# Counting-sort rank step: running per-bucket counts move to one segmented scan over a transposed layout, with the within-tile rank instructions issued back to back

A Trainium2 kernel in raw Bass, reviewed for correctness before it was run.

## The reference

~~~python
import numpy as np
import jax
import jax.numpy as jnp
def _softmax(x, axis=-1):
    return jax.nn.softmax(x, axis=axis)
def _gelu(x):
    return jax.nn.gelu(x, approximate=True)
def _silu(x):
    return jax.nn.silu(x)
def _sigmoid(x):
    return jax.nn.sigmoid(x)
def _layernorm(x, axis=-1, eps=1e-05):
    m = jnp.mean(x, axis=axis, keepdims=True)
    v = jnp.var(x, axis=axis, keepdims=True)
    return (x - m) / jnp.sqrt(v + eps)
def _scatter_add(tgt, idx, src, axis=0):
    return tgt.at[idx].add(src)
def _segment_sum(src, seg, n):
    return jax.ops.segment_sum(src, seg, n)
kernel_name = 'mk_gnn_resnorm_d2_gnn_r8_799a5f'
def setup_inputs(seed: int=0):
    np.random.seed(seed)
    _w = jnp.asarray
    def _rec_inputs():
        import jax
        import jax.numpy as jnp
        _gk = jax.random.key(seed)
        x = -0.0007083 + 1.001 * jax.random.normal(jax.random.fold_in(_gk, 1), (6250, 48), jnp.float32)
        src = jax.random.randint(jax.random.fold_in(_gk, 2), (200000,), 0, 6250, jnp.int32)
        dst = jnp.minimum((6250 * jax.random.uniform(jax.random.fold_in(_gk, 3), (200000,)) ** 2.0).astype(jnp.int32), 49999)
        _o = jnp.argsort(dst, stable=True)
        src = src[_o]
        dst = dst[_o]
        edge_attr_40 = jax.random.uniform(jax.random.fold_in(_gk, 12), (200000, 40), jnp.float32, 0.0, 1)
        edge_weight = jax.random.uniform(jax.random.fold_in(_gk, 14), (200000,), jnp.float32, 0.0, 7.99999)
        node_type_119 = jax.random.randint(jax.random.fold_in(_gk, 15), (6250,), 0, 119, jnp.int32)
        node_vec = jax.random.uniform(jax.random.fold_in(_gk, 16), (6250,), jnp.float32, 0.0, 3.99996)
        return (x, src, dst, edge_attr_40, edge_weight, node_type_119, node_vec)
    x, src, dst, edge_attr_40, edge_weight, node_type_119, node_vec = _rec_inputs()
    def _L0_gnn_setup():
        import jax, jax.numpy as jnp
        import numpy as np
        N = 6250
        E = 150000
        H = 48
        RBF = 40
        L = 4
        NELEM = 119
        G = 32
        CUT = 6.0
        def _ln(x, g, b):
            m = x.mean(-1, keepdims=True)
            v = ((x - m) ** 2).mean(-1, keepdims=True)
            return (x - m) * jax.lax.rsqrt(v + 1e-05) * g + b
        key = jax.random.key(seed)
        k = jax.random.split(key, 16)
        s = 0.1
        return {'h': jax.random.normal(k[0], (N, H), jnp.float32), 'edge_index': jax.random.randint(k[1], (2, E), 0, N), 'edge_attr': jax.random.uniform(k[2], (E, RBF), dtype=jnp.float32), 'distances': jax.random.uniform(k[3], (E,), dtype=jnp.float32) * 8.0, 'atom_z': jax.random.randint(k[4], (N,), 0, NELEM), 'node_mult': jax.random.uniform(k[5], (N,), dtype=jnp.float32) * 3.0 + 1.0, 'batch': jnp.sort(jax.random.randint(k[6], (N,), 0, 64)), 'Wq': jax.random.normal(k[7], (L, H, H), jnp.float32) * s, 'gq': jnp.ones((L, H), jnp.float32), 'bq': jnp.zeros((L, H), jnp.float32), 'Wk': jax.random.normal(k[8], (L, H, H), jnp.float32) * s, 'gk': jnp.ones((L, H), jnp.float32), 'bk': jnp.zeros((L, H), jnp.float32), 'Wm': jax.random.normal(k[9], (L, H, H), jnp.float32) * s, 'Wu': jax.random.normal(k[10], (L, 2 * H, H), jnp.float32) * s, 'go': jnp.ones((L, H), jnp.float32), 'bo': jnp.zeros((L, H), jnp.float32), 'F1W': jax.random.normal(k[11], (RBF, H), jnp.float32) * s, 'F1b': jnp.zeros((H,), jnp.float32), 'F2W': jax.random.normal(k[12], (H, H), jnp.float32) * s, 'F2b': jnp.zeros((H,), jnp.float32), 'gn': jnp.ones((H,), jnp.float32), 'bn': jnp.zeros((H,), jnp.float32), 'emb': jax.random.normal(k[13], (NELEM, G), jnp.float32) * 0.01, 'adapt': jax.random.normal(k[14], (G, G), jnp.float32) * 0.01}
    _L0_gnn_all = _L0_gnn_setup()
    _L0_gnn_in = {k: v for k, v in _L0_gnn_all.items() if k in ('Wq', 'gq', 'bq', 'Wk', 'gk', 'bk', 'Wm', 'Wu', 'go', 'bo', 'F1W', 'F1b', 'F2W', 'F2b', 'gn', 'bn', 'emb', 'adapt')}
    del _L0_gnn_all
    def _L1_gnn_setup():
        import jax, jax.numpy as jnp
        import numpy as np
        key = jax.random.key(seed)
        k1, k2 = jax.random.split(key)
        N, C, E = (12500, 48, 200000)
        label_mat = jax.random.uniform(k1, (N, C), dtype=jnp.float32)
        edge_index = jax.random.randint(k2, (2, E), 0, N, dtype=jnp.int64)
        return {'label_mat': label_mat, 'edge_index': edge_index, 'num_nodes': N}
    _L1_gnn_all = _L1_gnn_setup()
    _L1_gnn_in = {k: v for k, v in _L1_gnn_all.items() if k in ()}
    del _L1_gnn_all
    return {'x': x, 'src': src, 'dst': dst, 'edge_attr_40': edge_attr_40, 'edge_weight': edge_weight, 'node_type_119': node_type_119, 'node_vec': node_vec, 'L0_gnn_Wq': _L0_gnn_in['Wq'], 'L0_gnn_gq': _L0_gnn_in['gq'], 'L0_gnn_bq': _L0_gnn_in['bq'], 'L0_gnn_Wk': _L0_gnn_in['Wk'], 'L0_gnn_gk': _L0_gnn_in['gk'], 'L0_gnn_bk': _L0_gnn_in['bk'], 'L0_gnn_Wm': _L0_gnn_in['Wm'], 'L0_gnn_Wu': _L0_gnn_in['Wu'], 'L0_gnn_go': _L0_gnn_in['go'], 'L0_gnn_bo': _L0_gnn_in['bo'], 'L0_gnn_F1W': _L0_gnn_in['F1W'], 'L0_gnn_F1b': _L0_gnn_in['F1b'], 'L0_gnn_F2W': _L0_gnn_in['F2W'], 'L0_gnn_F2b': _L0_gnn_in['F2b'], 'L0_gnn_gn': _L0_gnn_in['gn'], 'L0_gnn_bn': _L0_gnn_in['bn'], 'L0_gnn_emb': _L0_gnn_in['emb'], 'L0_gnn_adapt': _L0_gnn_in['adapt']}
def reference(x, src, dst, edge_attr_40, edge_weight, node_type_119, node_vec, L0_gnn_Wq, L0_gnn_gq, L0_gnn_bq, L0_gnn_Wk, L0_gnn_gk, L0_gnn_bk, L0_gnn_Wm, L0_gnn_Wu, L0_gnn_go, L0_gnn_bo, L0_gnn_F1W, L0_gnn_F1b, L0_gnn_F2W, L0_gnn_F2b, L0_gnn_gn, L0_gnn_bn, L0_gnn_emb, L0_gnn_adapt):
    import jax
    import jax.numpy as jnp
    def _L0_gnn_ref(h, edge_index, edge_attr, distances, atom_z, node_mult, batch, Wq, gq, bq, Wk, gk, bk, Wm, Wu, go, bo, F1W, F1b, F2W, F2b, gn, bn, emb, adapt):
        import jax, jax.numpy as jnp
        import numpy as np
        N = 6250
        E = 150000
        H = 48
        RBF = 40
        L = 4
        NELEM = 119
        G = 32
        CUT = 6.0
        def _ln(x, g, b):
            m = x.mean(-1, keepdims=True)
            v = ((x - m) ** 2).mean(-1, keepdims=True)
            return (x - m) * jax.lax.rsqrt(v + 1e-05) * g + b
        src, dst = (edge_index[0], edge_index[1])
        gate = jax.nn.silu(edge_attr @ F1W + F1b) @ F2W + F2b
        ei = emb[atom_z[src]]
        ej = emb[atom_z[dst]]
        gate = gate + (ei * (ej @ adapt)).sum(-1, keepdims=True)
        cw = jnp.where(distances < CUT, 0.5 * (jnp.cos(jnp.pi * distances / CUT) + 1.0), 0.0)
        mj = node_mult[dst]
        msg = gate * h[dst] * (cw * mj)[:, None]
        agg = jax.ops.segment_sum(msg, src, num_segments=N)
        tot = jnp.clip(jax.ops.segment_sum(mj, src, num_segments=N), 1e-08, None)
        h = _ln(h + agg / tot[:, None], gn, bn)
        logm = jnp.log(jnp.clip(node_mult, 1.0, None))
        for i in range(L):
            Q = _ln(h @ Wq[i], gq[i], bq[i])
            K = _ln(h @ Wk[i], gk[i], bk[i])
            qi = Q[src]
            kj = K[dst]
            score = (qi * kj).sum(-1) + 0.1 * (edge_attr * qi[:, :RBF]).sum(-1) + logm[dst]
            smax = jax.ops.segment_max(score, src, num_segments=N)
            es = jnp.exp(jnp.minimum(score - smax[src], 20.0))
            denom = jax.ops.segment_sum(es, src, num_segments=N)
            alpha = es / (denom[src] + 1e-10)
            m = h[dst] @ Wm[i]
            aggi = jax.ops.segment_sum(alpha[:, None] * m, src, num_segments=N)
            z = jnp.concatenate([h, aggi], axis=-1) @ Wu[i]
            z = jnp.where(z > 0, z, 0.01 * z)
            h = _ln(h + z, go[i], bo[i])
        return h
    def _L1_gnn_ref(label_mat, edge_index, num_nodes):
        import jax, jax.numpy as jnp
        import numpy as np
        row, col = (edge_index[0], edge_index[1])
        self_loop = jnp.arange(num_nodes, dtype=row.dtype)
        row = jnp.concatenate([row, self_loop])
        col = jnp.concatenate([col, self_loop])
        ones = jnp.ones_like(row, dtype=label_mat.dtype)
        deg = jax.ops.segment_sum(ones, row, num_segments=num_nodes)
        deg_inv_sqrt = jnp.where(deg > 0, jax.lax.rsqrt(deg), 0.0)
        norm = deg_inv_sqrt[row] * deg_inv_sqrt[col]
        msgs = label_mat[row] * norm[:, None]
        out = jax.ops.segment_sum(msgs, col, num_segments=num_nodes)
        return out
    edge_index = jnp.stack([src, dst])
    batch0 = jnp.zeros((6250,), jnp.int32)
    x = _layernorm(x + _L0_gnn_ref(x, edge_index, edge_attr_40, edge_weight, node_type_119, node_vec, batch0, L0_gnn_Wq, L0_gnn_gq, L0_gnn_bq, L0_gnn_Wk, L0_gnn_gk, L0_gnn_bk, L0_gnn_Wm, L0_gnn_Wu, L0_gnn_go, L0_gnn_bo, L0_gnn_F1W, L0_gnn_F1b, L0_gnn_F2W, L0_gnn_F2b, L0_gnn_gn, L0_gnn_bn, L0_gnn_emb, L0_gnn_adapt), axis=-1)
    x = _layernorm(x + _L1_gnn_ref(x, edge_index, 6250), axis=-1)
    return x
_drawn_inputs = setup_inputs
def setup_inputs(seed=0):
    import zlib
    import numpy as np
    out = dict(_drawn_inputs(seed))
    spreads = {'L0_gnn_gq': (1.0, 0.2),
     'L0_gnn_bq': (0.0, 0.1),
     'L0_gnn_gk': (1.0, 0.2),
     'L0_gnn_bk': (0.0, 2.0),
     'L0_gnn_go': (1.0, 0.2),
     'L0_gnn_bo': (0.0, 0.1),
     'L0_gnn_F1b': (0.0, 2.0),
     'L0_gnn_F2b': (0.0, 0.468),
     'L0_gnn_gn': (1.0, 0.2),
     'L0_gnn_bn': (0.0, 0.1)}
    factors = {'L0_gnn_emb': 64.0, 'L0_gnn_adapt': 64.0}
    for name, (base, spread) in spreads.items():
        noise = np.random.default_rng([zlib.crc32(name.encode()), seed]).standard_normal(out[name].shape)
        drawn = base * np.exp(spread * noise) if base else spread * noise
        out[name] = jnp.asarray(drawn.astype(out[name].dtype))
    for name, factor in factors.items():
        out[name] = (out[name] * factor).astype(out[name].dtype)
    return out
~~~

## The kernel before

This version passed the check below.

Parts that the change does not touch are left out, as marked.

~~~python
from contextlib import ExitStack
import concourse.bass as bass
from concourse import mybir
F32 = mybir.dt.float32
I32 = mybir.dt.int32
BF16 = mybir.dt.bfloat16
ALU = mybir.AluOpType
ACT = mybir.ActivationFunctionType
AX = mybir.AxisListType.X
P = 128
N = 6250
E = 200000
H = 48
RBF = 40
L = 4
GF = 32
NELEM = 119
NB = (N + P) // P
NN = NB * P
T = 1568
S = P * T
TC = 28
PAIRS = T // TC // 2
ROW = 44
C_CW, C_DST, C_SRC = 40, 41, 42
ST = 50
ZROW = S + P
RT = 8
RPAIRS = T // RT // 2
RQ = 4
RLOOPS = T // RT // RQ
HC = 112
OFF = 64
BIG = 1e30
CUT = 6.0
PI = 3.14159265358979
class Chain:
    def __init__(self, eng, sem, base=0):
        self.eng, self.sem, self.base, self.k = eng, sem, base, 0
    def link(self, ins):
        self.k += 1
        ins.then_inc(self.sem, 1)
        self.eng.wait_ge(self.sem, self.base + self.k)
    def end(self, ins):
        self.k += 1
        ins.then_inc(self.sem, 1)
    def last(self, per):
        assert self.k == per, (self.k, per)
def flat(ap):
    return ap.rearrange("p a b -> p (a b)")
def build(nc, a):
    root = ExitStack()
    with root:
        def sb(name, shape, dt=F32, ctx=root):
            return ctx.enter_context(nc.sbuf_tensor(name, shape, dt))
        def sem(name, ctx=root):
            return ctx.enter_context(nc.semaphore(name))
# ... lines 58 to 63 left out
        def two(name, ctx=root):
            return [sem(f"{name}{h}", ctx) for h in range(2)]
        bank = [root.enter_context(nc.psum_tensor(f"bank{i}", [P, 512], F32)) for i in range(8)]
        edges = nc.dram_tensor("edges_by_src", (S, ROW), F32, kind="Internal").ap()
        bydst = nc.dram_tensor("edges_by_dst", (S, 2), I32, kind="Internal").ap()
        fill = nc.dram_tensor("fill_rows", (S + NN, H), F32, kind="Internal").ap()
        state = nc.dram_tensor("state_rows", (S + P + 1, ST), F32, kind="Internal").ap()
        nodes = nc.dram_tensor("node_rows", (NN, 2 * H), F32, kind="Internal").ap()
        elems = nc.dram_tensor("element_rows", (NELEM, 2 * GF), F32, kind="Internal").ap()
# ... lines 73 to 79 left out
        iota_b = sb("iota_b", [P, P], BF16)
        count = [sb(f"count{k}", [P, NB]) for k in range(2)]
        first_i = sb("first_i", [P, NB], I32)
        last_i = [sb(f"last_i{k}", [P, NB], I32) for k in range(2)]
# ... lines 84 to 87 left out
        with ExitStack() as ctx:
# ... lines 89 to 92 left out
            def _(pool):
                nc.gpsimd.iota(iota_i[:, :], [[1, P]], base=0, channel_multiplier=0).then_inc(iota_done, 1)
                nc.gpsimd.iota(pidx_i[:, :], [[0, 1]], base=0, channel_multiplier=1).then_inc(iota_done, 1)
            @block.vector
            def _(dve):
# ... lines 98 to 107 left out
        def sort(key):
            tag = "sd"[key]
            keys_in = a["dst_cols" if key else "src_cols"]
            other_in = a["src_cols" if key else "dst_cols"]
            with ExitStack() as sems_ctx, ExitStack() as clear_ctx, ExitStack() as ctx:
                def s_(name, shape, dt=F32):
                    return sb(f"{name}_{tag}", shape, dt, ctx)
                used = []
                def m_(name):
                    used.append(sem(f"{name}_{tag}", sems_ctx))
                    return used[-1]
                def mm_(name, k=2):
                    return [m_(f"{name}{h}") for h in range(k)]
                key_i = s_("key_i", [P, T], I32)
                oth_i = s_("oth_i", [P, T], I32)
                key_f = s_("key_f", [P, T])
                part_i = s_("part_i", [P, T], I32)
                lo_b = s_("lo_b", [P, T + RT], BF16)
                hi_b = s_("hi_b", [P, T + RT], BF16)
                w_all = s_("w_all", [P, T])
                w_tmp = s_("w_tmp", [P, T])
                half_pi = s_("half_pi", [P, 1])
                lo1 = [s_(f"lo1_{h}", [P, RT, P], BF16) for h in range(2)]
                hi1 = [s_(f"hi1_{h}", [P, RT, NB], BF16) for h in range(2)]
                lo1T = [s_(f"lo1T_{h}", [P, RT * P]) for h in range(2)]
                keyrow = [s_(f"keyrow_{h}", [P, RT * P], I32) for h in range(2)]
                seen = s_("seen", [P, RT + 1, NB])
                prod = s_("prod", [P, RT, NB])
                junk = s_("junk", [P, P])
                within = s_("within", [P, RT])
                base = s_("base", [P, RT])
                pos = [s_(f"pos_{q}", [P, RT], I32) for q in range(RQ)]
                rows = [s_(f"rows_{q}", [P, RT, ROW if key == 0 else 2], F32 if key == 0 else I32)
                        for q in range(RQ)]
                tot = s_("tot", [P, NB])
                incl = s_("incl", [P, NB])
                tmp = s_("tmp", [P, NB])
                mask = s_("mask", [P, NB])
                if key == 1:
                    pairs = s_("pairs", [P, T, 2], I32)
                    falls = s_("falls", [P, 1])
                    unsorted_i = s_("unsorted_i", [P, 1], I32)
                clear_ctx.callback(cleared, used)
                loaded, prep, chain = m_("loaded"), m_("prep"), m_("chain")
                hist_in, hist_out = mm_("hist_in"), m_("hist_out")
                hot, hist, prefix = mm_("hot"), mm_("tile_counts"), m_("prefix")
                seen_ok, got = mm_("seen_ok"), mm_("got")
                turned, turned_sb = mm_("turned"), mm_("turned_sb")
                row_dma, key_dma = mm_("row_dma", RQ), mm_("key_dma")
                sent = [sem(f"sent_{tag}{q}") for q in range(RQ)]
                keys_used, pos_ok = mm_("keys_used"), mm_("pos_ok", RQ)
                payload, rows_free = mm_("payload", RQ), mm_("rows_free", RQ)
                go, rank_chain = m_("go"), m_("rank_chain")
                sine, wchain = m_("sine"), m_("wchain")
                next_in, paired, falls_in = m_("next_in"), m_("paired"), m_("falls_in")
                next_free, order_chain = m_("next_free"), m_("order_chain")
                pairs_out = m_("pairs_out")
                tile_counts = [bank[0], bank[1]]
                got_ps = [bank[2], bank[3]]
                turn_ps = [bank[4], bank[5]]
                hist_ps = bank[6]
                tot_ps = bank[7]
                ea_v = a["edge_attr"].rearrange("(p t) f -> p t f", p=P)
                def one_hot(h, c0):
                    nc.vector.tensor_tensor(
                        lo1[h][:, :, :], iota_b[:, :].unsqueeze(1).broadcast_to([P, RT, P]),
                        lo_b[:, bass.ds(c0, RT)].unsqueeze(2).broadcast_to([P, RT, P]), ALU.is_equal)
                    nc.vector.tensor_tensor(
                        hi1[h][:, :, :], iota_b[:, 0:NB].unsqueeze(1).broadcast_to([P, RT, NB]),
                        hi_b[:, bass.ds(c0, RT)].unsqueeze(2).broadcast_to([P, RT, NB]), ALU.is_equal
                    ).then_inc(hist_in[h], 1)
                def check_order():
                    with nc.Block() as block:
                        @block.sync
                        def _(sp):
# ... lines 183 to 185 left out
                            last_row = (P - 1) * T
                            sp.wait_ge(next_free, 1)
                            sp.dma_start(part_i[0:P - 1, :],
                                         line[1:1 + last_row].rearrange("(p t) -> p t", t=T)).then_inc(next_in, 16)
# ... lines 190 to 201 left out
                        def _(pe):
                            pe.wait_ge(falls_in, 1)
                            nc.tensor.matmul(tile_counts[0][:, 0:1], ones[:, :], falls[:, :], start=True, stop=True
                                             ).then_inc(falls_in, 1)
                        @block.vector
                        def _(dve):
                            c = Chain(dve, order_chain)
                            nc.vector.memset(part_i[:, :], NN).then_inc(next_free, 1)
                            dve.wait_ge(loaded, 32)
                            dve.wait_ge(next_in, 32)
                            c.link(nc.vector.tensor_tensor(w_all[:, :], part_i[:, :], key_i[:, :], ALU.is_lt))
                            nc.vector.tensor_reduce(falls[:, :], w_all[:, :], AX, ALU.add).then_inc(falls_in, 1)
                            dve.wait_ge(falls_in, 2)
                            c.link(nc.vector.tensor_copy(unsorted_i[:, :], tile_counts[0][:, 0:1]))
                def histogram():
                    with nc.Block() as block:
                        histogram_block(block)
                def histogram_block(block):
                    if key == 0:
                        @block.sync
                        def _(sp):
# ... lines 223 to 248 left out
                    def _(pe):
                        pe.wait_ge(prep, 1)
                        nc.tensor.matmul(hist_ps[:, 0:NB], lo1[0][:, 0, :], hi1[0][:, 0, :], start=True, stop=False,
                                         skip_group_check=True).then_inc(hist_out, 1)
                        with pe.Fori(0, RPAIRS) as i:
                            for h in range(2):
                                pe.wait_ge(hist_in[h], i + 1)
                                for j in range(RT):
                                    ins = nc.tensor.matmul(hist_ps[:, 0:NB], lo1[h][:, j, :], hi1[h][:, j, :],
                                                           start=False, stop=False, skip_group_check=True)
                                ins.then_inc(hot[h], 1)
                        pe.wait_ge(prep, 2)
                        nc.tensor.matmul(hist_ps[:, 0:NB], lo1[0][:, 0, :], hi1[0][:, 0, :], start=False, stop=True,
                                         skip_group_check=True).then_inc(hist_out, 1)
                        pe.wait_ge(prep, 3)
                        nc.tensor.matmul(tot_ps[:, 0:NB], ones[:, :], count[key][:, :], start=True, stop=True)
                        nc.tensor.matmul(tot_ps[:, 64:64 + NB], after[:, :], count[key][:, :], start=True,
                                         stop=True).then_inc(prefix, 1)
                    @block.vector
                    def _(dve):
# ... lines 269 to 272 left out
                        c.link(nc.vector.memset(hi_b[:, T:T + RT], 0.0))
                        c.link(nc.vector.memset(lo1[0][:, 0, :], 0.0))
                        nc.vector.memset(hi1[0][:, 0, :], 0.0).then_inc(prep, 1)
                        dve.wait_ge(prep, 1)
                        if key == 0:
                            dve.wait_ge(loaded, 48)
                            w.link(nc.vector.tensor_single_scalar(w_all[:, :], w_tmp[:, :], 0.5 / CUT, ALU.mult))
# ... lines 280 to 293 left out
                        c.link(nc.vector.tensor_copy(hi_b[:, 0:T], part_i[:, :]))
                        dve.wait_ge(hist_out, 1)
                        for h in range(2):
                            nc.vector.sem_inc(hot[h], 1)
                        with dve.Fori(0, RPAIRS) as i:
                            for h in range(2):
                                dve.wait_ge(hot[h], i + 1)
                                one_hot(h, (2 * i + h) * RT)
                        if key == 0:
                            dve.wait_ge(sine, 1)
                            w.link(nc.vector.tensor_scalar(w_all[:, :], w_all[:, :], 0.5, 0.5, ALU.mult, ALU.add))
                            w.link(nc.vector.tensor_tensor(w_all[:, :], w_all[:, :], w_tmp[:, :], ALU.mult))
                        for h in range(2):
                            dve.wait_ge(hot[h], RPAIRS + 1)
                        c.link(nc.vector.memset(lo1[0][:, 0, :], 0.0))
                        nc.vector.memset(hi1[0][:, 0, :], 0.0).then_inc(prep, 1)
                        dve.wait_ge(hist_out, 2)
                        nc.vector.tensor_copy(count[key][:, :], hist_ps[:, 0:NB]).then_inc(prep, 1)
                        dve.wait_ge(prep, 3)
                        dve.wait_ge(prefix, 1)
                        c.link(nc.vector.tensor_copy(tot[:, :], tot_ps[:, 0:NB]))
                        c.link(nc.vector.tensor_tensor_scan(incl[:, :], ones[:, 0:NB], tot[:, :], 0.0,
                                                            ALU.mult, ALU.add))
                        c.link(nc.vector.tensor_tensor(incl[:, :], incl[:, :], tot[:, :], ALU.subtract))
                        c.link(nc.vector.tensor_tensor(seen[:, RT, :], incl[:, :], tot_ps[:, 64:64 + NB], ALU.add))
                        c.link(nc.vector.tensor_single_scalar(mask[:, :], count[key][:, :], 0.0, ALU.is_gt))
                        c.link(nc.vector.tensor_tensor(tmp[:, :], seen[:, RT, :], count[key][:, :], ALU.add))
                        c.link(nc.vector.tensor_single_scalar(tmp[:, :], tmp[:, :], -1.0 - ZROW, ALU.add))
                        c.link(nc.vector.tensor_tensor(tmp[:, :], tmp[:, :], mask[:, :], ALU.mult))
                        c.link(nc.vector.tensor_single_scalar(tmp[:, :], tmp[:, :], float(ZROW), ALU.add))
                        if key == 0:
                            c.link(nc.vector.tensor_copy(last_i[0][:, :], tmp[:, :]))
                            c.link(nc.vector.tensor_scalar(incl[:, :], iota_f[:, 0:NB], float(P), pidx[:, 0:1],
                                                           ALU.mult, ALU.add))
                            c.link(nc.vector.tensor_single_scalar(incl[:, :], incl[:, :], float(S), ALU.add))
                            c.link(nc.vector.tensor_tensor(tmp[:, :], seen[:, RT, :], incl[:, :], ALU.subtract))
                            c.link(nc.vector.tensor_tensor(tmp[:, :], tmp[:, :], mask[:, :], ALU.mult))
                            c.link(nc.vector.tensor_tensor(tmp[:, :], tmp[:, :], incl[:, :], ALU.add))
                            c.link(nc.vector.tensor_copy(first_i[:, :], tmp[:, :]))
                def rank():
                    with nc.Block() as block:
                        rank_block(block)
                def rank_block(block):
                    @block.sync
                    def _(sp):
                        krow = a["dst_rows" if key else "src_rows"]
                        def load(i, q):
                            k = RQ * i + q
                            sp.dma_start(keyrow[q % 2][:, :],
                                         krow[:, bass.ds(k * (RT * P), RT * P)].broadcast_to([P, RT * P])
                                         ).then_inc(key_dma[q % 2], 16)
                            if key == 0:
                                sp.dma_start(rows[q][:, :, 0:RBF], ea_v[:, bass.ds(k * RT, RT), :]
                                             ).then_inc(row_dma[q], 16)
                        for q in range(RQ):
                            nc.sync.sem_inc(rows_free[q], 1)
                            if q >= 2:
                                sp.wait_ge(keys_used[q % 2], q // 2)
                            load(0, q)
                        with sp.Fori(1, RLOOPS) as i:
                            for q in range(RQ):
                                sp.wait_ge(sent[q], 16 * RT * i)
                                nc.sync.sem_inc(rows_free[q], 1)
                                sp.wait_ge(keys_used[q % 2], (RQ // 2) * i + q // 2)
                                load(i, q)
                        for q in range(RQ):
                            sp.wait_ge(sent[q], 16 * RT * RLOOPS)
                    @block.scalar
                    def _(act):
                        with act.Fori(0, RLOOPS) as i:
                            for q in range(RQ):
                                h, n = q % 2, (RQ // 2) * i + q // 2 + 1
                                c0 = (RQ * i + q) * RT
                                act.wait_ge(turned[h], n)
                                nc.scalar.copy(lo1T[h][:, :], bank_bf(turn_ps[h])).then_inc(turned_sb[h], 1)
                                act.wait_ge(rows_free[q], i + 1)
                                if key == 0:
                                    act.wait_ge(row_dma[q], 16 * i + 16)
                                    nc.scalar.copy(rows[q][:, :, C_CW], w_all[:, bass.ds(c0, RT)])
# ... lines 373 to 378 left out
                                    nc.scalar.copy(rows[q][:, :, 1], key_i[:, bass.ds(c0, RT)]
                                                   ).then_inc(payload[q], 1)
                    @block.gpsimd
                    def _(pool):
                        out = edges if key == 0 else bydst
                        with pool.Fori(0, RLOOPS) as i:
                            for q in range(RQ):
                                pool.wait_ge(pos_ok[q], i + 1)
                                pool.wait_ge(payload[q], i + 1)
                                nc.gpsimd.sem_inc(go, 1)
                                for j in range(RT):
                                    nc.gpsimd.indirect_dma_start(
                                        out=out[:, :],
                                        out_offset=bass.IndirectOffsetOnAxis(ap=pos[q][:, j:j + 1], axis=0),
                                        in_=rows[q][:, j, :], in_offset=None).then_inc(sent[q], 16)
                    @block.tensor
                    def _(pe):
                        with pe.Fori(0, RLOOPS) as i:
                            for q in range(RQ):
                                h, n = q % 2, (RQ // 2) * i + q // 2 + 1
                                pe.wait_ge(hist_in[h], RPAIRS + n)
                                for j in range(RT):
                                    nc.tensor.transpose(bank_bf(turn_ps[h])[:, j * P:(j + 1) * P], lo1[h][:, j, :],
                                                        ident_b[:, :])
                                nc.tensor.matmul(tile_counts[h][:, 0:NB], lo1[h][:, 0, :], hi1[h][:, 0, :],
                                                 start=True, stop=True).then_inc(turned[h], 1)
                                for j in range(1, RT):
                                    ins = nc.tensor.matmul(tile_counts[h][:, j * NB:(j + 1) * NB], lo1[h][:, j, :],
                                                           hi1[h][:, j, :], start=True, stop=True)
                                ins.then_inc(hist[h], 1)
                                pe.wait_ge(turned_sb[h], n)
                                pe.wait_ge(seen_ok[h], n)
                                for j in range(RT):
                                    ins = nc.tensor.matmul(got_ps[h][:, j * NB:(j + 1) * NB],
                                                           lo1T[h][:, j * P:(j + 1) * P], seen[:, j, :],
                                                           start=True, stop=True)
                                ins.then_inc(got[h], 1)
                    @block.vector
                    def _(dve):
                        one_hot(0, 0)
                        per = RQ * (1 + 2 * (RT - 1) + 3)
                        with dve.Fori(0, RLOOPS) as i:
                            c = Chain(dve, rank_chain, per * i)
                            for q in range(RQ):
                                h, n = q % 2, (RQ // 2) * i + q // 2 + 1
                                k = RQ * i + q
                                dve.wait_ge(hist[h], n)
                                dve.wait_ge(key_dma[h], 16 * n)
                                c.link(nc.vector.tensor_copy(seen[:, 0, :], seen[:, RT, :]))
                                for j in range(RT):
                                    add = nc.vector.tensor_tensor(seen[:, j + 1, :], seen[:, j, :],
                                                                  tile_counts[h][:, j * NB:(j + 1) * NB], ALU.add)
                                    add.then_inc(seen_ok[h] if j == RT - 1 else rank_chain, 1)
                                    nc.vector.scalar_tensor_tensor(
                                        junk[:, :], keyrow[h][:, j * P:(j + 1) * P],
                                        key_f[:, bass.ds(k * RT + j, 1)],
                                        before[:, :], ALU.is_equal, ALU.mult, accum_out=within[:, j:j + 1]
                                    ).then_inc(keys_used[h] if j == RT - 1 else rank_chain, 1)
                                    if j == RT - 1:
                                        dve.wait_ge(seen_ok[h], n)
                                        dve.wait_ge(keys_used[h], n)
                                    else:
                                        c.k += 2
                                        dve.wait_ge(rank_chain, c.base + c.k)
                                one_hot(1 - h, (k + 1) * RT)
                                dve.wait_ge(got[h], n)
                                c.link(nc.vector.tensor_tensor(
                                    prod[:, :, :], got_ps[h][:, 0:RT * NB].rearrange("p (j n) -> p j n", j=RT),
                                    hi1[h][:, :, :], ALU.mult))
                                c.link(nc.vector.tensor_reduce(base[:, :], prod[:, :, :], AX, ALU.add))
                                c.link(nc.vector.tensor_tensor(base[:, :], base[:, :], within[:, :], ALU.add))
                                dve.wait_ge(rows_free[q], i + 1)
                                nc.vector.tensor_copy(pos[q][:, :], base[:, :]).then_inc(pos_ok[q], 1)
                            c.last(per)
                if key == 0:
                    histogram()
                    rank()
                else:
                    check_order()
                    with nc.If(nc.values_load(unsorted_i[0:1, 0:1], min_val=0, max_val=S) > 0):
                        histogram()
                        rank()
        def bank_bf(b):
            return b[:, :].bitcast(BF16)
        sort(0)
        sort(1)
        passes(nc, a, root, sb, sem, two, bank, (edges, bydst, fill, state, nodes, elems),
               (iota_f, iota_b, pidx, ident, ones, after, count, first_i, last_i))
NGRP = (NB + 3) // 4
GATE_BANK = 10
def pass_sems(two, sem):
    names = ("row_landed", "fill_landed", "so_stored", "rows_used", "g_used", "qi_ready",
             "prod_done", "s_ready", "coef_ready", "v_done", "so_ready", "flags_ready", "cf_ready")
    d = {n: two(n) for n in names}
    for kind in ("init", "layer", "nbr"):
        d["g_landed", kind] = two(f"g_landed_{kind}")
        d["chain", kind] = sem(f"pass_chain_{kind}")
    return d
def passes(nc, a, root, sb, sem, two, bank, tabs, cst):
    edges, bydst, fill, state, nodes, elems = tabs
    iota_f, iota_b, pidx, ident, ones, after, count, first_i, last_i = cst
    qnodes = nc.dram_tensor("source_rows", (NN, H), F32, kind="Internal").ap()
    NCH = T // TC
    srcf = sb("srcf", [P, T])
    same = sb("same", [P, T])
    logm = sb("logm", [P, T])
    hc = sb("hc", [P, NB, HC])
    GW = 2 * TC * 2 * H
    arena = sb("arena", [P, 2 * GW])
    g_all = arena[:, 0:GW].rearrange("p (a t f) -> p a t f", a=2, t=TC)
# ... lines 489 to 542 left out
    PS = pass_sems(two, sem)
# ... lines 544 to 552 left out
    HALF = TC // 2
    dst_parts = ns[:, :, :].rearrange("p n f -> p (n f)")[:, 0:T].bitcast(BF16)
    dst_lo, dst_hi = dst_parts[:, 0:T], dst_parts[:, T:2 * T]
    hot_rows = [flat(ce[e][:, :, :]).bitcast(BF16) for e in range(2)]
    dst_lo1 = [r[:, 0:HALF * P].rearrange("p (t f) -> p t f", f=P) for r in hot_rows]
    dst_hi1 = [r[:, HALF * P:HALF * (P + NB)].rearrange("p (t f) -> p t f", f=NB) for r in hot_rows]
    dst_hot, dst_used, dst_done = two("dst_hot"), two("dst_used"), sem("dst_done")
    def root_site(name):
        return sem(f"var_{name}"), sem(f"std_{name}")
    qn = xv48
    nrow = sq_all[:, 0:NB * 2 * H].rearrange("p (n f) -> p n f", f=2 * H)
# ... lines 564 to 667 left out
    def publish_sems(kind):
        return [sem(f"{n}_{kind}") for n in ("table", "scattered", "began")]
    publish("init", 0, qn, ((slice(0, 2 * H), nrow),), publish_sems("init"))
    def edge_pass(kind, run):
# ... lines 672 to 679 left out
        with ExitStack() as ctx:
# ... lines 681 to 844 left out
            def _(dve):
                if kind == "init":
                    nc.vector.sem_inc(gate_read, 1)
                    dve.wait_ge(dst_done, 1)
                    for e in range(2):
                        nc.vector.sem_inc(dst_used[e], 1)
                per = {"init": 22, "layer": 30, "nbr": 4}[kind]
                with dve.Fori(0, PAIRS) as i:
                    c = Chain(dve, m["chain", kind], (run * PAIRS + i) * per)
                    for h in range(2):
                        n = done * PAIRS + i + 1
# ... lines 856 to 884 left out
                        if kind != "nbr":
                            dve.wait_ge(m["qi_ready"][h], n + 1)
                            dve.wait_ge(m["cf_ready"][h], n)
                            c.link(nc.vector.tensor_copy(qi[h][:, :, 0], qc[:, :]))
                            c.link(nc.vector.tensor_tensor_scan(flat(qi[h][:, :, :]), flat(cf[h][:, 0:H, :]),
                                                                flat(qi[h][:, :, :]), 0.0, ALU.mult, ALU.add))
                            c.link(nc.vector.tensor_copy(qc[:, :], qi[h][:, :, TC]))
                        if kind == "layer":
# ... lines 893 to 906 left out
                            c.link(nc.vector.tensor_tensor(d1[h][:, :], mx[h][:, 0:TC], mx[h][:, 1:TC + 1],
                                                           ALU.subtract))
                            c.link(nc.vector.scalar_tensor_tensor(d1[h][:, :], d1[h][:, :], 0.0, pen[:, :],
                                                                  ALU.min, ALU.add))
                            c.link(nc.vector.tensor_tensor(d2[h][:, :], sc[h][:, :], mx[h][:, 1:TC + 1],
                                                           ALU.subtract))
                            nc.vector.tensor_single_scalar(d2[h][:, :], d2[h][:, :], 20.0, ALU.min
                                                           ).then_inc(m["s_ready"][h], 1)
# ... lines 915 to 953 left out
                        dve.wait_ge(m["g_used"][h], n + 1)
                        nc.vector.tensor_tensor_scan(flat(v[h][:, 0:w, :]), flat(coef[h][:, 0:w, :]),
                                                     flat(v[h][:, 0:w, :]), 0.0, ALU.mult, ALU.add
                                                     ).then_inc(m["v_done"][h], 1)
                        dve.wait_ge(m["v_done"][h], n)
# ... lines 959 to 961 left out
                        else:
                            c.link(nc.vector.tensor_copy(vc[:, 0:w], v[h][:, 0:w, TC]))
                    c.last(per)
                if kind == "init":
                    for e in range(2):
                        dve.wait_ge(dst_used[e], 2 * PAIRS + 1)
                    nc.vector.memset(dst_hi1[0][:, 0, :], 0.0).then_inc(dst_done, 1)
    GQ = TC // 4
# ... lines 970 to 972 left out
    def crossings(tag):
        with ExitStack() as ctx:
# ... lines 975 to 983 left out
            def _(pe):
                if tag == "init":
                    pe.wait_ge(dst_done, 4)
                    nc.tensor.matmul(bank[1][:, 0:NB], ones[:, :], count[1][:, :], start=True, stop=True)
                    nc.tensor.matmul(bank[2][:, 0:NB], after[:, :], count[1][:, :], start=True, stop=True
                                     ).then_inc(dst_done, 1)
                pe.wait_ge(wanted, 2)
# ... lines 991 to 993 left out
            def _(dve):
# ... lines 995 to 997 left out
                if tag == "init":
                    c.link(nc.vector.tensor_single_scalar(logm[:, :], logm[:, :], 1.0, ALU.max))
                    nc.vector.tensor_copy(count[1][:, :], bank[6][:, 0:NB]).then_inc(dst_done, 1)
                    for h in range(2):
                        c.link(nc.vector.memset(ce[h][:, :, 0], 0.0))
                    dve.wait_ge(dst_done, 5)
                    tot, incl, tmp, mask = (x2[:, o * NB:(o + 1) * NB] for o in range(4))
                    c.link(nc.vector.tensor_copy(tot, bank[1][:, 0:NB]))
                    c.link(nc.vector.tensor_tensor_scan(incl, ones[:, 0:NB], tot, 0.0, ALU.mult, ALU.add))
                    c.link(nc.vector.tensor_tensor(incl, incl, tot, ALU.subtract))
                    c.link(nc.vector.tensor_tensor(tmp, incl, bank[2][:, 0:NB], ALU.add))
                    c.link(nc.vector.tensor_single_scalar(mask, count[1][:, :], 0.0, ALU.is_gt))
                    c.link(nc.vector.tensor_tensor(tmp, tmp, count[1][:, :], ALU.add))
                    c.link(nc.vector.tensor_single_scalar(tmp, tmp, -1.0 - ZROW, ALU.add))
                    c.link(nc.vector.tensor_tensor(tmp, tmp, mask, ALU.mult))
                    c.link(nc.vector.tensor_single_scalar(tmp, tmp, float(ZROW), ALU.add))
                    c.link(nc.vector.tensor_copy(last_i[1][:, :], tmp))
                dve.wait_ge(shifted, 16)
                dve.wait_ge(wanted, 1)
# ... lines 1017 to 1019 left out
                dve.wait_ge(wanted, 2)
                junk = sq_all[:, 0:T]
                c.link(nc.vector.tensor_scalar(junk, srcf[:, :], srcf[:, 0:1], None, ALU.is_equal))
                c.link(nc.vector.tensor_reduce(nrun[:, :], junk, AX, ALU.add))
                c.link(nc.vector.tensor_scalar(fix_f[:, :], pidx[:, :], float(T - 1), -1.0 - S, ALU.mult, ALU.add))
                c.link(nc.vector.tensor_tensor(fix_f[:, :], fix_f[:, :], nrun[:, :], ALU.add))
# ... lines 1026 to 1037 left out
    GB = 7
    NG = NB // GB
# ... lines 1040 to 1042 left out
    FIN = 12
    fin_carry, fin_before_exp = 2, 9
    def fin_pool(run, key):
        nc.gpsimd.indirect_dma_start(
            out=fx[:, :], out_offset=None, in_=state,
# ... lines 1048 to 1055 left out
        for j in range(NB):
            nc.gpsimd.indirect_dma_start(
                out=ns[:, j, :], out_offset=None, in_=state,
                in_offset=bass.IndirectOffsetOnAxis(ap=last_i[key][:, j:j + 1], axis=0)
            ).then_inc(ns_got[j // GB], 16)
    def fin_pe(pe, run):
# ... lines 1062 to 1075 left out
    def fin_dve(dve, run):
# ... lines 1077 to 1082 left out
        c.link(nc.vector.tensor_tensor_scan(mcar[:, 1:P + 1], penc[:, :], mr[:, :], -BIG, ALU.add, ALU.max))
        c.link(nc.vector.tensor_tensor(arg[:, 0:P], mr[:, :], mcar[:, 1:P + 1], ALU.subtract))
        c.link(nc.vector.tensor_tensor(arg[:, P:2 * P], mcar[:, 0:P], mcar[:, 1:P + 1], ALU.subtract))
        nc.vector.scalar_tensor_tensor(arg[:, P:2 * P], arg[:, P:2 * P], 0.0, penc[:, :], ALU.min, ALU.add
# ... lines 1087 to 1104 left out
    T_SEMS = ("agg_ok", "t1", "t1_sb", "z_ok", "var_h", "std_h", "h_ok", "t2", "t2_sb", "qk_ps", "sq_ok",
# ... lines 1106 to 1133 left out
    def turnover(kind, l):
# ... lines 1135 to 1142 left out
        with ExitStack() as ctx:
# ... lines 1144 to 1294 left out
            def _(dve):
# ... lines 1296 to 1305 left out
                else:
                    c.link(nc.vector.memset(vc[:, :], 0.0))
                    nc.vector.tensor_single_scalar(dis[:, :], count[0][:, :], 1.0, ALU.add).then_inc(deg_root[0], 1)
                    dve.wait_ge(deg_root[1], 1)
                    c.link(nc.vector.reciprocal(dis[:, :], dis[:, :]))
# ... lines 1311 to 1365 left out
                def rows_end(g):
                    if has_qk:
# ... lines 1368 to 1370 left out
                        for o in range(2):
# ... lines 1372 to 1375 left out
                            c.k += 1
                        dve.wait_ge(c.sem, c.base + c.k)
                        x = blocks(rows144[:, :, 0:2 * H], g)
                        for o in range(2):
# ... lines 1380 to 1462 left out
def kernel(**inputs):
# ... lines 1464 to 1495 left out
    aps = {k: nc.dram_tensor(f"in_{k}", v.shape, mybir.dt.from_np(v.dtype), kind="ExternalInput").ap()
           for k, v in arrays.items()}
    aps["out"] = nc.dram_tensor("out_0", (N, H), F32, kind="ExternalOutput").ap()
# ... lines 1499 to 1502 left out
~~~

## The change

The rank loop of the counting sort kept a running count per bucket through eight dependent Vector adds per group of eight tiles, each followed by a semaphore wait. The new version stores `seen` as bucket by tile. The tile counts go into columns 1 to 8 of a matching PSUM view, the carry goes into column 0, and one `tensor_tensor_scan` computes all the prefixes; a `carry_on` mask, zero at each bucket's first column, restarts the sum. With that chain gone and a separate `junk` row per tile, the eight within-tile comparisons are issued without waits between them, which shortens the Vector critical path.

~~~diff
--- before.py
+++ after.py
@@ -130,11 +130,12 @@
                 lo1 = [s_(f"lo1_{h}", [P, RT, P], BF16) for h in range(2)]
                 hi1 = [s_(f"hi1_{h}", [P, RT, NB], BF16) for h in range(2)]
                 lo1T = [s_(f"lo1T_{h}", [P, RT * P]) for h in range(2)]
                 keyrow = [s_(f"keyrow_{h}", [P, RT * P], I32) for h in range(2)]
-                seen = s_("seen", [P, RT + 1, NB])
+                seen = s_("seen", [P, NB, RT + 1])
+                carry_on = s_("carry_on", [P, NB, RT + 1])
                 prod = s_("prod", [P, RT, NB])
-                junk = s_("junk", [P, P])
+                junk = s_("junk", [P, RT, P])
                 within = s_("within", [P, RT])
                 base = s_("base", [P, RT])
                 pos = [s_(f"pos_{q}", [P, RT], I32) for q in range(RQ)]
                 rows = [s_(f"rows_{q}", [P, RT, ROW if key == 0 else 2], F32 if key == 0 else I32)
@@ -314,26 +315,28 @@
                         c.link(nc.vector.tensor_copy(tot[:, :], tot_ps[:, 0:NB]))
                         c.link(nc.vector.tensor_tensor_scan(incl[:, :], ones[:, 0:NB], tot[:, :], 0.0,
                                                             ALU.mult, ALU.add))
                         c.link(nc.vector.tensor_tensor(incl[:, :], incl[:, :], tot[:, :], ALU.subtract))
-                        c.link(nc.vector.tensor_tensor(seen[:, RT, :], incl[:, :], tot_ps[:, 64:64 + NB], ALU.add))
+                        c.link(nc.vector.tensor_tensor(seen[:, :, RT], incl[:, :], tot_ps[:, 64:64 + NB], ALU.add))
                         c.link(nc.vector.tensor_single_scalar(mask[:, :], count[key][:, :], 0.0, ALU.is_gt))
-                        c.link(nc.vector.tensor_tensor(tmp[:, :], seen[:, RT, :], count[key][:, :], ALU.add))
+                        c.link(nc.vector.tensor_tensor(tmp[:, :], seen[:, :, RT], count[key][:, :], ALU.add))
                         c.link(nc.vector.tensor_single_scalar(tmp[:, :], tmp[:, :], -1.0 - ZROW, ALU.add))
                         c.link(nc.vector.tensor_tensor(tmp[:, :], tmp[:, :], mask[:, :], ALU.mult))
                         c.link(nc.vector.tensor_single_scalar(tmp[:, :], tmp[:, :], float(ZROW), ALU.add))
                         if key == 0:
                             c.link(nc.vector.tensor_copy(last_i[0][:, :], tmp[:, :]))
                             c.link(nc.vector.tensor_scalar(incl[:, :], iota_f[:, 0:NB], float(P), pidx[:, 0:1],
                                                            ALU.mult, ALU.add))
                             c.link(nc.vector.tensor_single_scalar(incl[:, :], incl[:, :], float(S), ALU.add))
-                            c.link(nc.vector.tensor_tensor(tmp[:, :], seen[:, RT, :], incl[:, :], ALU.subtract))
+                            c.link(nc.vector.tensor_tensor(tmp[:, :], seen[:, :, RT], incl[:, :], ALU.subtract))
                             c.link(nc.vector.tensor_tensor(tmp[:, :], tmp[:, :], mask[:, :], ALU.mult))
                             c.link(nc.vector.tensor_tensor(tmp[:, :], tmp[:, :], incl[:, :], ALU.add))
                             c.link(nc.vector.tensor_copy(first_i[:, :], tmp[:, :]))
                 def rank():
                     with nc.Block() as block:
                         rank_block(block)
+                def counts_of(h):
+                    return tile_counts[h][:, 0:NB * (RT + 1)].rearrange("p (n j) -> p n j", n=NB)
                 def rank_block(block):
                     @block.sync
                     def _(sp):
                         krow = a["dst_rows" if key else "src_rows"]
@@ -399,48 +402,49 @@
                                 pe.wait_ge(hist_in[h], RPAIRS + n)
                                 for j in range(RT):
                                     nc.tensor.transpose(bank_bf(turn_ps[h])[:, j * P:(j + 1) * P], lo1[h][:, j, :],
                                                         ident_b[:, :])
-                                nc.tensor.matmul(tile_counts[h][:, 0:NB], lo1[h][:, 0, :], hi1[h][:, 0, :],
+                                nc.tensor.matmul(counts_of(h)[:, :, 1], lo1[h][:, 0, :], hi1[h][:, 0, :],
                                                  start=True, stop=True).then_inc(turned[h], 1)
                                 for j in range(1, RT):
-                                    ins = nc.tensor.matmul(tile_counts[h][:, j * NB:(j + 1) * NB], lo1[h][:, j, :],
+                                    ins = nc.tensor.matmul(counts_of(h)[:, :, j + 1], lo1[h][:, j, :],
                                                            hi1[h][:, j, :], start=True, stop=True)
                                 ins.then_inc(hist[h], 1)
                                 pe.wait_ge(turned_sb[h], n)
                                 pe.wait_ge(seen_ok[h], n)
                                 for j in range(RT):
                                     ins = nc.tensor.matmul(got_ps[h][:, j * NB:(j + 1) * NB],
-                                                           lo1T[h][:, j * P:(j + 1) * P], seen[:, j, :],
+                                                           lo1T[h][:, j * P:(j + 1) * P], seen[:, :, j],
                                                            start=True, stop=True)
                                 ins.then_inc(got[h], 1)
                     @block.vector
                     def _(dve):
                         one_hot(0, 0)
-                        per = RQ * (1 + 2 * (RT - 1) + 3)
+                        nc.vector.memset(carry_on[:, :, :], 1.0).then_inc(next_free, 1)
+                        dve.wait_ge(next_free, 1 + key)
+                        nc.vector.memset(carry_on[:, :, 0], 0.0).then_inc(next_free, 1)
+                        dve.wait_ge(next_free, 2 + key)
+                        per = RQ * (1 + (RT - 1) + 3)
                         with dve.Fori(0, RLOOPS) as i:
                             c = Chain(dve, rank_chain, per * i)
                             for q in range(RQ):
                                 h, n = q % 2, (RQ // 2) * i + q // 2 + 1
                                 k = RQ * i + q
                                 dve.wait_ge(hist[h], n)
                                 dve.wait_ge(key_dma[h], 16 * n)
-                                c.link(nc.vector.tensor_copy(seen[:, 0, :], seen[:, RT, :]))
+                                c.link(nc.vector.tensor_copy(counts_of(h)[:, :, 0], seen[:, :, RT]))
+                                nc.vector.tensor_tensor_scan(
+                                    flat(seen[:, :, :]), flat(carry_on[:, :, :]), flat(counts_of(h)), 0.0, ALU.mult, ALU.add).then_inc(seen_ok[h], 1)
                                 for j in range(RT):
-                                    add = nc.vector.tensor_tensor(seen[:, j + 1, :], seen[:, j, :],
-                                                                  tile_counts[h][:, j * NB:(j + 1) * NB], ALU.add)
-                                    add.then_inc(seen_ok[h] if j == RT - 1 else rank_chain, 1)
                                     nc.vector.scalar_tensor_tensor(
-                                        junk[:, :], keyrow[h][:, j * P:(j + 1) * P],
+                                        junk[:, j, :], keyrow[h][:, j * P:(j + 1) * P],
                                         key_f[:, bass.ds(k * RT + j, 1)],
                                         before[:, :], ALU.is_equal, ALU.mult, accum_out=within[:, j:j + 1]
                                     ).then_inc(keys_used[h] if j == RT - 1 else rank_chain, 1)
-                                    if j == RT - 1:
-                                        dve.wait_ge(seen_ok[h], n)
-                                        dve.wait_ge(keys_used[h], n)
-                                    else:
-                                        c.k += 2
-                                        dve.wait_ge(rank_chain, c.base + c.k)
+                                c.k += RT - 1
+                                dve.wait_ge(rank_chain, c.base + c.k)
+                                dve.wait_ge(seen_ok[h], n)
+                                dve.wait_ge(keys_used[h], n)
                                 one_hot(1 - h, (k + 1) * RT)
                                 dve.wait_ge(got[h], n)
                                 c.link(nc.vector.tensor_tensor(
                                     prod[:, :, :], got_ps[h][:, 0:RT * NB].rearrange("p (j n) -> p j n", j=RT),
@@ -459,10 +463,16 @@
                         histogram()
                         rank()
         def bank_bf(b):
             return b[:, :].bitcast(BF16)
-        sort(0)
-        sort(1)
+        try:
+            sort(0)
+        except BaseException as e:
+            raise e.__context__ or e
+        try:
+            sort(1)
+        except BaseException as e:
+            raise e.__context__ or e
         passes(nc, a, root, sb, sem, two, bank, (edges, bydst, fill, state, nodes, elems),
                (iota_f, iota_b, pidx, ident, ones, after, count, first_i, last_i))
 NGRP = (NB + 3) // 4
 GATE_BANK = 10
~~~

## The check

The check is the build for the chip, then a run in the instruction-level simulator with its race detector on. The run must end, and the outputs must be finite and agree with the reference within bounds. The ways it can end:

A. it passes
B. a data race: two accesses to the same memory (SBUF, PSUM or DRAM) that nothing orders, a PSUM bank conflict among them
C. a semaphore race: a wait that different increments can meet, or an increment or clear that is not ordered with a wait and can change what the wait sees
D. deadlock or hang: instructions wait on each other for ever, whether the build finds the cycle, the simulator stops, or the run times out
E. NaN or inf turns up in an output or on the way
F. wrong values: finite, but they differ from the reference by more than the check allows
G. a read of memory that was never written or still holds another tile's data, or an access out of bounds
H. the build refuses the kernel: no space, an operand or instruction that the hardware rules do not allow, or a check of the builder such as low-precision accumulation
I. the chip stops the program with an error

## The review, before the run

**Shapes and bank limits.** NB = 6378 // 128 = 49 and RT = 8, so `counts_of(h)` covers 49 × 9 = 441 fp32 of a 512-element bank. The matmul output `counts_of(h)[:, :, j + 1]` is 49 elements at step 9, with last offset 8 + 48·9 = 440. It is slow but stays in one bank. `flat` merges steps 9 and 1 into one run of 441, so the scan's three operands agree.

**Scan meaning.** An existing use, `incl` from `ones` and `tot`, fixes the form as state = data0·state + data1. With `carry_on[:, :, 0]` zero, each bucket restarts from column 0, the old `seen[:, :, RT]`. Column j + 1 then adds tile j. The matmul reads `seen[:, :, j]`, the count before tile j, as before. Values stay near 200,704, exact in fp32.

**PSUM.** Only `flat(counts_of(h))` is a PSUM input; `carry_on` is SBUF. The Trainium skill's "PSUM — Partial Sum Buffer" allows VectorE one PSUM tensor input and 4-byte writes. It also says a starting matmul clears bits over the bank, not data. Columns 1 to 8 therefore survive the later starts, as the old eight regions did. Column 0 is rewritten by the Vector engine every time, so the scan reads nothing unwritten.

**Bank `tile_counts[h]`.** PE writes it, then `ins.then_inc(hist[h], 1)`. The Vector engine waits on `hist[h]` before copying into column 0, and `c.link` orders that copy before the scan. PE is then parked at `pe.wait_ge(seen_ok[h], n)`, which the scan raises. PE returns to this bank only after the next `hist_in[h]`, issued one q later and after the scan was awaited. There is no overlap with ACT, which reads banks 4 and 5.

**Buffer `seen`.** The PE reads finish before `dve.wait_ge(got[h], n)`, so the next scan cannot overwrite them. The copy out of column RT is linked before the scan writes. The histogram writes that column before the first trip, and every shown use has the new index order.

**Semaphore counts.** `rank_chain` gets one copy, seven comparisons and three links per q: 11, times 4 is 44, which equals `per = RQ * (1 + (RT - 1) + 3)`. The wait at `c.base + c.k` needs all seven comparisons, and no later increment can stand in. `seen_ok[h]` and `keys_used[h]` each rise once per visit, matching n.

**`next_free`.** For key 0 it goes 0, 1, 2 against waits 1 and 2. For key 1 the shown increment in `check_order` leaves it at 1, then waits of 2 and 3. A further increment in the omitted lines would weaken the first wait; none is suggested by the code shown. The semaphore is in `used`, so it is cleared.

**Early release of `keyrow[h]`.** Only the last comparison raises `keys_used[h]`, while the first seven are no longer awaited before it is issued. SP may then reload `keyrow[h]`. This rests on in-order Vector completion. The passing version relies on the same thing in `one_hot`, where PE reads `lo1` behind an increment attached only to the `hi1` instruction.

**Back-to-back comparisons.** Each writes its own `junk[:, j, :]` and `within[:, j:j + 1]`. All eight are awaited before `within` is read or `junk` is reused.

**Space.** Growth is 1764 + 3584 bytes per partition, on a sort footprint near 82 KiB by the shapes shown. That is well inside SBUF.

**Least trusted.** The scan with a PSUM operand and the step-9 matmul output are new forms for this code, so the builder could object. The `raise e.__context__ or e` wrappers around `sort(0)` and `sort(1)` show that a build error was being chased there. They change nothing on success, and no refused operand remains that can be named.

A 70%, B 6%, C 3%, D 3%, E 2%, F 3%, G 2%, H 10%, I 1%

Forecast: A

## The result

The version passed the check.

## Which parts matter

Each of these was run through the same check:

- the change without its part at lines 419 to 433 (from `per = RQ * (1 + 2 * (RT - 1) + 3)`) of the kernel before: was refused by the build ("AssertionError: tensor_tensor free size mismatch: AP[0] has 9 elements per partition, AP[2] has 49 elements per partition /   line 456, in sort: rank() /   line 336, in rank: rank_block(block)")
- the change without its part at lines 437 to 464 (from `if j == RT - 1:`) of the kernel before: was refused by the build ("AssertionError: assertion failed: bass.cur_block.is_none() /   line 1505, in kernel: build(nc, aps) /   line 469, in build: sort(0)")

## Why

The result covers the whole version: the build, a simulator run with the race detector on, and the comparison with the reference. The reasons for single places below are readings of the code, except where a run is named.

**Bank `tile_counts[h]`.** PE writes columns 1 to 8 and then signals with `ins.then_inc(hist[h], 1)`. The Vector engine waits on `hist[h]`, copies the carry into column 0 through `c.link`, and then scans. Later in its own program PE stops at `pe.wait_ge(seen_ok[h], n)`, which only the scan raises, so it cannot reach its next writes to that bank while the scan reads it. Raising `seen_ok[h]` from the copy instead would have let PE read `seen` too early (not run).

**Meaning of the scan.** `carry_on` is one everywhere except column 0, so each bucket restarts from its own carry. Column j + 1 adds tile j, and `seen[:, :, j]` is the count before tile j. Without the zeros in column 0, sums would run from one bucket into the next and positions would be wrong (not run). All 441 elements of the flat view are written before every scan: eight columns by matmuls, one by the copy.

**Index order.** One run decides that the loop body had to move with the layout. Without the part at lines 419 to 433 the build refused it: "tensor_tensor free size mismatch: AP[0] has 9 elements per partition, AP[2] has 49 elements per partition". That is the old add writing `seen[:, j + 1, :]`, now 9 wide, against 49 counts. The old copy `seen[:, 0, :]` from `seen[:, RT, :]` stands before it in the code and has 9 elements on both sides. The size check did not name it; the add is what exposed the stale layout.

**Chain count.** Each q adds one copy, seven comparisons and three links to `rank_chain`, which is 11, or 44 per trip over four q. This equals `per`. The old tail has `c.k += 2` seven times, giving 18 per q and 72 per trip. In code order its first wait, after j = 0, would ask for 3 when only the copy and one comparison had signalled, a count of 2.

The run without the part at lines 437 to 464 was refused with "assertion failed: bass.cur_block.is_none()". That part also holds the wrappers around `sort(0)` and `sort(1)`. A likely reading is that `c.last(per)` raised first (72 against 44), and the cleanup `clear_ctx.callback(cleared, used)` then failed and covered the first error. The printed message does not prove this. It fits that the other run, which kept `raise e.__context__ or e`, reported a specific mismatch.

**`next_free`.** In sort 1, `check_order` has already raised it once, so the waits are `1 + key` and `2 + key`. Without `+ key`, the first wait could pass on the old increment and the two memsets of `carry_on` would be unordered (not run).

**`keyrow[h]`, `within`, `junk`.** Each comparison writes its own slice, and all eight are awaited before `within` is read. SP is released by the last comparison alone, which relies on the Vector engine finishing in order. Keeping a single shared `junk` row would have put eight writes in one place with no wait between them (not run).

**Not settled.** Both runs stopped at the build, so neither shows which new wait is necessary, or what the simulator would say with one removed. No run isolates the wrappers.

## On a chip

The Trainium skill's "PSUM — Partial Sum Buffer" allows a VectorE read and a 4-byte write of PSUM with one PSUM tensor input, but says a non-contiguous access pattern slows matmuls significantly, so the step-9 output of `counts_of(h)[:, :, j + 1]` may cost time that a correctness pass does not show. Releasing `keyrow[h]` on the last of eight comparisons rests on Vector instructions finishing in order; "TensorE: Matmul & The Clock Gate" states a strict FIFO Vector queue but nothing of completion order, and no chip run is shown.

## The review in hindsight

The forecast was right. The deciding steps were the arithmetic on `rank_chain` (11 per q, 44 per trip, equal to `per`), the offset of `next_free` by `key`, and the bank argument that PE is parked at `pe.wait_ge(seen_ok[h], n)` while the Vector engine writes column 0 and scans. The check that "every shown use has the new index order" turned out to be the point on which one of the two partial runs was refused.

One step was weak. The wrappers `raise e.__context__ or e` were taken to show that a build error was being chased, and 10% went to H partly on that. The code supports less: as the review itself said, they do nothing on success, and on failure they raise the earlier exception where there is one, as the two refusals suggest. They say nothing about whether the final operands are legal. On the scan's PSUM operand the review had already cited the rule that applies, one PSUM tensor input per VectorE instruction.

## What to carry to other kernels

When a buffer's axes are swapped, check in every use which axis each index names, not the element count alone: an old index on both sides of a copy can agree in size, and here the build named an add against a tensor of another width, not the stale copy before it. When waits are merged, recount the increments of one trip against the constant the chain asserts. When a build error names a cleanup or block-state assertion, look for an earlier exception hidden behind it before judging the code it points at.
